# A change to a kernel

A Trainium2 kernel in raw Bass. Each change is traced through the code before it is run; then its result is given, and at the end why.

## The inputs

From the reference program:

~~~python
kernel_name = 'mk_decoder_postln_d2_seqx_r4_c6d460'
~~~

The reference program's inputs, by name, type and shape:

~~~text
x: float32 [4, 512, 512]
ctx_1024: float32 [4, 512, 256]
L0_attn_q_w: float32 [512, 512]
L0_attn_q_b: float32 [512]
L0_attn_k_w: float32 [512, 512]
L0_attn_k_b: float32 [512]
L0_attn_v_w: float32 [512, 512]
L0_attn_v_b: float32 [512]
L0_attn_o_w: float32 [512, 512]
L0_attn_o_b: float32 [512]
L0_xattn_in_proj_w: float32 [512, 256]
L0_xattn_conv_w: float32 [512, 1, 4]
L0_xattn_conv_b: float32 [512]
L0_xattn_x_proj_w: float32 [48, 512]
L0_xattn_dt_proj_w: float32 [512, 16]
L0_xattn_dt_proj_b: float32 [512]
L0_xattn_A_log: float32 [512, 16]
L0_xattn_D: float32 [512]
L0_ffn_w_fc: float32 [1280, 512]
L0_ffn_w_proj: float32 [512, 1280]
L1_attn_weight_qkv: float32 [768, 512]
L1_attn_weight_proj: float32 [512, 512]
L1_xattn_Wq: float32 [512, 2048]
L1_xattn_Wk: float32 [256, 2048]
L1_xattn_Wv: float32 [256, 2048]
L1_xattn_Wo: float32 [2048, 512]
L1_xattn_gq: float32 [128]
L1_xattn_gk: float32 [128]
L1_ffn_lut: float32 [16]
L1_ffn_gate_idx: int32 [1376, 512]
L1_ffn_up_idx: int32 [1376, 512]
L1_ffn_down_idx: int32 [512, 1376]
~~~

## The kernel

This version passes the check below. Parts that the changes do not touch are left out, as marked.

~~~python
from contextlib import ExitStack
import numpy as np
import concourse.bass as bass
from concourse import mybir
F32 = mybir.dt.float32
F32R = mybir.dt.float32r
I32 = mybir.dt.int32
U32 = mybir.dt.uint32
ALU = mybir.AluOpType
ACT = mybir.ActivationFunctionType
AX = mybir.AxisListType
P = 128
B, S, D = 4, 512, 512
KD = D // P
NT = S // P
# ... lines 16 to 26 left out
XH, XD = 16, 128
XI = XH * XD
F1 = 1376
KF1 = (F1 + P - 1) // P
FR1 = F1 - (KF1 - 1) * P
LUT = 16
NIDX = 3 * D * F1
# ... lines 34 to 40 stand in the diff
HR = 6
SBUF_END = 229344
LN_EPS = 1e-5
START = 1
STORED0 = 16
def after(c, per, k):
    return c * per + k
# ... lines 48 to 59 left out
def build(nc, io, stages=5):
# ... lines 61 to 64 left out
    wkv_dram = nc.dram_tensor("wkv_dram", [XH // 4, 2, P, 2 * KC * 4 * XD], F32).ap()
    kept = [nc.dram_tensor(f"x{n}_dram", [B, S, D], F32).ap() for n in range(1, 6)]
    with ExitStack() as ctx:
# ... lines 68 to 71 left out
        bank = [ctx.enter_context(nc.psum_tensor(f"bank{i}", [P, 512], F32)) for i in range(8)]
        sb = Space(nc, 16512)
        ident = sb("ident", [P, P])
        ones = sb("ones", [P, P])
        blockmask = sb("blockmask", [P, P])
        hmask = sb("hmask", [P, 4, H0])
        hexp = sb("hexp", [H0, D])
        xc = sb("xc", [P, 2, NT, D])
        xT_at = sb.at
# ... lines 81 to 89 stand in the diff
        passed = sem("passed")
        ones_set = sem("ones_set")
        x_loaded = [sem("x_loaded0"), sem("x_loaded1")]
        ln_sum = sem("ln_sum")
        ln_stats = sem("ln_stats")
        ln_moments = sem("ln_moments")
        ln_eps = sem("ln_eps")
        ln_rstd = sem("ln_rstd")
        ln_shift = sem("ln_shift")
        ln_out = sem("ln_out")
# ... lines 100 to 102 left out
        v_full = sem("v_full")
# ... lines 104 to 199 left out
        PER_A = [0, 4 + KF0, 16, len(TILES4) // B, 4 + KF1]
        RING = [2, 4, 4, 3, 4]
        PER_V = [0, 4, 4, 4 * XH + 4, KF1 + 4]
        PER_T = [8, 4, 4, 4, 4]
        A0, V0, T0 = ([sum(per[:n]) * B for n in range(6)] for per in (PER_A, PER_V, PER_T))
# ... lines 205 to 208 left out
        def hold(eng):
            eng.sem_inc(passed, 1)
        def ln_first(dve, T, k, free, psum, x, scalar=None):
# ... lines 212 to 222 left out
        def ln_pool(pool, T, k):
            pool.wait_ge(ln_moments, START + T + 1)
            hold(pool)
            pool.tensor_scalar(rstd[:, k, 1:2], mv[:, k, 1:2], LN_EPS, None, ALU.add).then_inc(ln_eps, 1)
            pool.wait_ge(ln_eps, START + T + 1)
            pool.tensor_tensor(rstd[:, k, 0:1], rstd[:, k, 1:2], mhalf[:, 0:1], ALU.pow).then_inc(ln_rstd, 1)
# ... lines 229 to 251 left out
        A = s1("A", [P, KI, NST])
# ... lines 253 to 321 left out
        s4 = Space(nc, shared_end)
        oT = s4("oT", [P, XH, S]); woh = s4("woh", [P, 2, D])
        oT_end = s4.at
        s5w = Space(nc, oT_end)
        v4 = s4("v4", [P, 2, NT, 4 * XD])
        kt4 = s4("kt4", [P, NT, 4 * XD])
        q_hi = s4("q_hi", [P, S], F32R); q_lo = s4("q_lo", [P, S], F32R)
        k_hi = s4("k_hi", [P, S], F32R); k_lo = s4("k_lo", [P, S], F32R)
        rq = s4("rq", [P, 2, 2, 4]); kss = s4("kss", [P, NT, 4])
        o_hi3 = Space(nc, s4.at)("o_hi3", [P, 2, S], F32R); o_lo3 = Space(nc, s4.at + 2 * 4 * S)("o_lo3", [P, 2, S], F32R)
        p4 = s4("p4", [P, NT, S])
# ... lines 333 to 338 stand in the diff
        ctx4 = s4("ctx4", [P, KC, S]); g2 = s4("g2", [P, 4]); lut = s4("lut_sb", [P, LUT])
        ctx_hi = s4("ctx_hi", [P, KC, S], F32R); ctx_lo = s4("ctx_lo", [P, KC, S], F32R)
        wxq = s4("wxq", [P, 2, KD, P])
        wxk = s4("wxk", [P, KC, 4 * XD]); wxk_s = s4("wxk_s", [P, 2, KC, 4 * XD], F32R)
        wxv = s4("wxv", [P, KC, 4 * XD]); wxv_s = s4("wxv_s", [P, 2, KC, 4 * XD], F32R)
        s3w = Space(nc, s4.at)
        wqkv = s3w("wqkv", [P, KD, QKV]); wpr = s3w("wpr", [P, KD, D])
        sq = s4("sq", [P, S]); kr = s4("kr", [P, S])
        x_hi3 = Space(nc, xT_at)("x_hi3", [P, KD, S], F32R); x_lo3 = s4("x_lo3", [P, KD, S], F32R)
        wxq_s = s4("wxq_s", [P, 2, 2, KD, P], F32R)
# ... lines 349 to 358 left out
        GROUPS = XH // 4
# ... lines 360 to 362 left out
        k_sum = sem("k_sum"); k_mean = sem("k_mean"); k_pow = sem("k_pow"); k_scaled = sem("k_scaled")
# ... lines 364 to 376 left out
        lut_step = sem("lut_step"); w_out = [sem("w_out0"), sem("w_out1")]; h5_ready = sem("h5_ready")
# ... lines 378 to 394 left out
        def _(sp):
# ... lines 396 to 470 left out
            if stages >= 4:
# ... lines 472 to 506 left out
                def back_wxkv(c, g):
                    if g:
                        sp.wait_ge(a_done, max(evicted4(c, "v", g - 1, 3), evicted4(c, "k", g - 1, 3)))
                    else:
                        sp.wait_ge(a_done, evicted4(c - 1, "k", GROUPS - 1, 3))
                    sp.wait_ge(wxv_stored, START + 16 * GROUPS)
                    sp.dma_start(wxv_s[:, :, :, :].rearrange("p e k n -> p (e k n)").bitcast(F32), wkv_dram[g, 0, :, :]).then_inc(wxv_back, 16)
                    sp.wait_ge(wxk_stored, START + 16 * GROUPS)
# ... lines 515 to 523 left out
                def load_idx(n):
                    if n >= 2:
                        sp.wait_ge(lut_step, START + 19 * (n - 1))
                    sp.dma_start(idx[:, n % 2, :], io["idx"][bass.ds(n, 1), :, :].rearrange("a p n -> p (a n)")).then_inc(idx_in[n % 2], 16)
                def store_unit(n):
                    sp.wait_ge(lut_step, START + 19 * (n + 1))
                    sp.dma_start(w_dram.rearrange("(u p n) -> u p n", p=P, n=UL)[bass.ds(n, 1), :, :]
                                 .rearrange("a p n -> p (a n)"), val[:, 4 * (n % 2), :]).then_inc(w_out[n % 2], 16)
# ... lines 532 to 536 left out
                for c in range(B):
                    for p in (c % 2,):
                        if c == 0:
                            sp.wait_ge(stored, STORED0 + 32 * B + 16 * (B - 1))
                            sp.wait_ge(ln_sum, START + T0[3] - 2 * 4)
                            sp.dma_start(xc[:, 0, 0:NT - 1, :], rows_of(kept[2], 0)[:, 0:NT - 1, :]).then_inc(x_first, 16)
                            sp.wait_ge(stored, STORED0 + 48 * B)
                            sp.dma_start(xc[:, 0, NT - 1:NT, :], rows_of(kept[2], 0)[:, NT - 1:NT, :]).then_inc(x_loaded[0], 16)
                            load_wxk(1)
                            load_wxv(1)
                        for hh in range(XH):
                            g, n = hh // 4, FIRST[c] + sum(LUTS[c][:hh // 4])
                            if hh % 4 == 0:
                                load_idx(n)
                                if g and LUTS[c][g - 1] == 2:
# ... lines 552 to 558 stand in the diff
                                    store_wxq(0)
                                    store_wxkv(0)
                                if hh + 1 < XH:
# ... lines 562 to 564 left out
                                if hh % 4 == 3 and hh // 4 + 1 < GROUPS:
                                    store_wxkv(hh // 4 + 1)
                                if hh % 4 == 3 and hh // 4 + 2 < GROUPS:
# ... lines 568 to 579 left out
                                back_wxkv(c + 1, 0)
                        if c == B - 1 and stages >= 5:
                            load_chunk(4, 0, 0, rows_of)
# ... lines 583 to 595 stand in the diff
            if stages >= 5:
                for c in range(1, B):
                    load_chunk(4, c, c % 2, rows_of)
            sp.wait_ge(stored, STORED0 + 16 * B * stages)
        @block.tensor
        def _(pe):
# ... lines 602 to 876 left out
            if stages >= 4:
# ... lines 878 to 898 left out
                def keys(c, g, tiles):
                    pe.wait_ge(ctx_split, START + c + 1)
                    if c:
                        pe.wait_ge(wxk_back, START + 16 * after(c - 1, GROUPS, g + 1))
# ... lines 903 to 909 left out
                def values(c, g):
                    pe.wait_ge(ctx_split, START + c + 1)
                    if c:
                        pe.wait_ge(wxv_back, START + 16 * after(c - 1, GROUPS, g + 1))
# ... lines 914 to 920 left out
                def turn_x(c, ks):
                    if c:
                        pe.wait_ge(x_loaded[c % 2], START + x_count(3, c // 2))
                    else:
                        pe.wait_ge(x_first, START + 32)
                        pe.wait_ge(ln_out, START + T0[2] + 4 * (B - 1) + 1)
                    for k in ks:
                        d = bank4(c, "x", k)
                        for t in range(NT):
                            x = xc[:, c % 2, t, :] if c or t < NT - 1 else xo[:, 0, :]
                            m = pe.transpose(d[:, t * P:(t + 1) * P], x[:, k * P:(k + 1) * P], ident[:, :])
                        m.then_inc(a_full, 1)
                def queries(c, hh):
# ... lines 934 to 939 left out
                    pe.wait_ge(x3_split, START + after(c, KD, KD))
                    d = bank4(c, "q", hh)
                    three4(d[:, :], [p for k in range(KD) for p in (
# ... lines 943 to 949 stand in the diff
                    m.then_inc(a_full, 1)
                def query_squares(c, hh):
                    ready4(c, "q", hh)
# ... lines 953 to 956 left out
                def scores(c, hh):
                    pe.wait_ge(q_split, START + after(c, XH, hh + 1))
                    pe.wait_ge(k_split, START + after(c, XH, hh + 1))
                    for t in range(NT):
                        if c and hh == 0:
                            pe.wait_ge(ln_sum, START + T0[3] + after(c - 1, 4, t + 1))
# ... lines 963 to 976 left out
                def out_rounded(c, hh):
                    pe.wait_ge(o_split, START + after(c, XH, hh + 1))
                    for t in range(NT):
# ... lines 980 to 983 left out
                        if hh == XH - 1:
                            m.then_inc(v_full, 1)
# ... lines 986 to 1094 left out
        def _(act):
# ... lines 1096 to 1176 left out
            for c in range(B):
                more = c + 1 < B
                for U in range(NU):
# ... lines 1180 to 1182 left out
                    for n in range(2):
                        G = 2 * (c * NU + U) + n
                        act.wait_ge(scanned, START + max(0, G - 1))
                        act.activation(bank[2 + n][:, :], dt[:, c % 2, et, :], ACT.Exp,
                                       scale=A[:, et, 2 * w + n:2 * w + n + 1]).then_inc(dA_ready, 1)
# ... lines 1188 to 1276 left out
            if stages >= 3:
# ... lines 1278 to 1295 left out
                def exps(c, b):
                    s = sce[:, b * H0:(b + 1) * H0, 0:b + 1]
                    act.wait_ge(sm_sub, START + after(c, B, b + 1))
                    act.activation(s, s, ACT.Exp, scale=float(HD) ** -0.5).then_inc(sm_exp, 1)
# ... lines 1300 to 1311 left out
                for c in range(B):
# ... lines 1313 to 1317 left out
                    if c == B - 1 and stages >= 4:
                        act.wait_ge(ctx4_loaded, START + 16)
                        act.activation(ctx_hi[:, :, :], ctx4[:, :, :], ACT.Copy).then_inc(ctx_rounded, 1)
                        act.wait_ge(wxk_loaded, START + 16)
                        act.activation(wxk_hi, wxk[:, :, :], ACT.Copy).then_inc(wxk_rounded, 1)
                        act.wait_ge(wxv_loaded, START + 16)
                        act.activation(wxv_hi, wxv[:, :, :], ACT.Copy).then_inc(wxv_rounded, 1)
# ... lines 1325 to 1336 left out
            if stages >= 4:
                act.wait_ge(stage_loaded[3], START + L0[3])
                for c in range(B):
                    for p in (c % 2,):
                        def got(*name):
# ... lines 1342 to 1350 stand in the diff
                        def x_rounded3(c, ks):
                            for k in ks:
                                bring(x_hi3[:, k, :], got(c, "x", k))
# ... lines 1354 to 1357 left out
                        def turned_keys(c, hh):
                            act.wait_ge(g2_ready, START + 1)
                            act.wait_ge(k_split, START + after(c, XH, hh))
                            bring(kr[:, :], got(c, "kT", hh), scale=g2[:, 2:3])
                            act.wait_ge(a_done, evicted4(c, "kT", hh))
                            act.activation(k_hi[:, :], kr[:, :], ACT.Copy).then_inc(k_rounded, 1)
                        def exps(hh):
                            for t in range(NT):
                                act.wait_ge(nmax_ready, START + after(c, 4 * XH, 4 * hh + t + 1))
                                act.activation(p4[:, t, :], bank[4 + t][:, :], ACT.Exp, bias=sm4[:, 4 + t:5 + t],
                                               scale=rq[:, hh % 2, 1, t:t + 1], accum_out=sm4[:, 8 + t:9 + t]).then_inc(p_exp, 1)
                        def round_wxq(n):
# ... lines 1370 to 1372 left out
                            act.activation(wxq_hi[:, n % 2, :, :], wxq[:, n % 2, :, :], ACT.Copy).then_inc(wxq_rounded, 1)
                        def round_wxk(n):
                            act.wait_ge(wxk_loaded, START + 16 * (n + 1))
                            act.wait_ge(wxk_stored, START + 16 * n)
                            act.activation(wxk_hi, wxk[:, :, :], ACT.Copy).then_inc(wxk_rounded, 1)
                        def round_wxv(n):
                            act.wait_ge(wxv_loaded, START + 16 * (n + 1))
                            act.wait_ge(wxv_stored, START + 16 * n)
                            act.activation(wxv_hi, wxv[:, :, :], ACT.Copy).then_inc(wxv_rounded, 1)
                        def round_ctx(n):
                            act.wait_ge(ctx4_loaded, START + 16 * (n + 1))
                            act.activation(ctx_hi[:, :, :], ctx4[:, :, :], ACT.Copy).then_inc(ctx_rounded, 1)
                        def round_out(hh):
# ... lines 1386 to 1389 left out
                            act.activation(o_hi3[:, hh % 2, :], oT[:, hh, :], ACT.Copy)
                            if hh == 0:
                                act.wait_ge(a_full, evicted4(c, "o", XH - 1))
                            act.activation(w_hi3[:, hh % 2, :], woh[:, hh % 2, :], ACT.Copy).then_inc(o_rounded, 1)
                        if c == 0:
                            act.wait_ge(v_full, START + V0[3])
                            round_wxq(0)
                            round_wxq(1)
                            keys(0, 0, range(NT))
                            values(0, 0)
                            x_rounded3(0, range(KD))
# ... lines 1401 to 1406 stand in the diff
                            if hh:
                                bring(oT[:, hh - 1, :], got(c, "o", hh - 1))
                            if c == 0 and hh + 2 < XH:
                                round_wxq(hh + 2)
                            if c == 0 and hh % 4 == 0 and hh // 4 + 1 < GROUPS:
                                round_wxv(hh // 4 + 1)
                            if c == 0 and hh % 4 == 1 and hh // 4 + 1 < GROUPS:
# ... lines 1414 to 1443 left out
                            values(c + 1, 0)
            if stages >= 5:
                act.wait_ge(a_done, START + A0[4])
# ... lines 1447 to 1453 stand in the diff
                    n, k = slices[j]
                    act.dma_start((wg, wu)[n][:, k, :], wd[n, :].rearrange("(k p n) -> p k n", p=P, n=F1)[:, k, :])\
                        .then_inc(slice_in[j % 2], 16)
# ... lines 1457 to 1463 left out
                for j, (n, k) in enumerate(slices):
# ... lines 1465 to 1467 left out
                    act.activation((wg_hi, wu_hi)[n][:, k, :], (wg, wu)[n][:, k, :], ACT.Copy).then_inc(w_rounded, 1)
# ... lines 1469 to 1472 left out
                for c in range(B):
                    for f, f0, fw in tiles(F1):
# ... lines 1475 to 1477 left out
                        if c == 0:
# ... lines 1479 to 1481 left out
                            act.activation(wdn_hi[0:fw, f, :], wdn[0:fw, f, :], ACT.Copy).then_inc(down_rounded, 1)
# ... lines 1483 to 1487 left out
                        elif c:
                            act.wait_ge(v_full, START + V0[4] + after(c, PER_V[4], 0))
                        act.activation(h5_hi[0:fw, f % HR5, :], h5[0:fw, f % 2, :], ACT.Copy).then_inc(h5_rounded, 1)
# ... lines 1491 to 1493 left out
        def _(dve):
            def norms(n, c, psum_of, x_of, dst_of, k0, v0, scalar=None, between=()):
                def first(t):
                    dve.wait_ge(v_full, START + V0[n] + after(c, PER_V[n], v0 + t + 1))
                    ln_first(dve, T0[n] + after(c, PER_T[n], k0 + t), t % 2, T0[n] + after(c, PER_T[n], max(0, k0 + t - 1)), psum_of(t), x_of(t), scalar)
                def last(t):
                    ln_last(dve, T0[n] + after(c, PER_T[n], k0 + t), t % 2, dst_of(t))
                first(0)
                for step in between:
                    step()
                for t in range(1, NT):
                    first(t)
                    last(t - 1)
                last(NT - 1)
# ... lines 1508 to 1532 left out
            def minus_rest(c, m):
                two = slice(2 * m, 2 * m + 2)
                dve.wait_ge(sp_p, START + after(c, 2, m + 1))
                dve.scalar_tensor_tensor(e_t[:, two, :], one_e[:, two, :], -1.0, e_t[:, two, :], ALU.add, ALU.subtract).then_inc(sp_s, 1)
            def logs_rest(c):
                dve.wait_ge(sp_l, START + c + 1)
                for m in range(2):
                    two = slice(2 * m, 2 * m + 2)
                    dve.tensor_tensor(e_t[:, two, :], one_e[:, two, :], e_t[:, two, :], ALU.subtract).then_inc(sp_a, 1)
            def add_relu(c):
                for m in range(2):
                    two = slice(2 * m, 2 * m + 2)
# ... lines 1545 to 1696 left out
            if stages >= 3:
                dve.wait_ge(stage_loaded[2], START + L0[2])
                for c in range(B):
                    for p in (c % 2,):
# ... lines 1701 to 1770 left out
                        elif stages >= 4:
                            dve.wait_ge(ctx_rounded, START + 1)
                            dve.tensor_tensor(ctx_lo[:, :, :], ctx4[:, :, :], ctx_hi[:, :, :], ALU.subtract).then_inc(ctx_split, 1)
                            dve.wait_ge(wxk_rounded, START + 1)
                            dve.tensor_tensor(wxk_lo, wxk[:, :, :], wxk_hi, ALU.subtract).then_inc(wxk_split, 1)
                            dve.wait_ge(wxv_rounded, START + 1)
                            dve.tensor_tensor(wxv_lo, wxv[:, :, :], wxv_hi, ALU.subtract).then_inc(wxv_split, 1)
                        first(3)
                        last(3)
            if stages >= 4:
                dve.wait_ge(stage_loaded[3], START + L0[3])
                dve.tensor_tensor(g2[:, 2:3], g2[:, 0:1], g2[:, 1:2], ALU.mult).then_inc(g2_ready, 1)
# ... lines 1783 to 1786 left out
                dve.wait_ge(lx_ready, START + 2)
                def masks(n):
                    r = n % 2
# ... lines 1790 to 1797 stand in the diff
                    dve.tensor_scalar(val[:, s, :].bitcast(U32), msk[:, 0, :].bitcast(U32), lx[:, j:j + 1], le[:, j:j + 1],
                                      ALU.bitwise_and, ALU.bitwise_xor).then_inc(lut_step, 1)
                def choose(s, m, other, n, done):
                    dve.wait_ge(lut_step, START + 19 * n + done)
                    hold(dve)
                    dve.copy_predicated(val[:, s, :], m, val[:, other, :]).then_inc(lut_step, 1)
                def first_pair(n):
                    s = 4 * (n % 2)
                    dve.wait_ge(w_out[n % 2], START + 16 * (n // 2))
                    dve.wait_ge(lut_step, START + 19 * n + 4)
                    entry(0, s)
                    entry(1, 1)
                    choose(s, msk[:, 1, :], 1, n, 6)
                def second_pair(n):
                    s = 4 * (n % 2)
                    entry(2, 2)
                    entry(3, 3)
                    choose(2, msk[:, 1, :], 3, n, 9)
                    choose(s, msk[:, 2, :], 2, n, 10)
                def third_pair(n):
                    dve.wait_ge(lut_step, START + 19 * n + 11)
                    entry(4, 1)
                    entry(5, 2)
                    choose(1, msk[:, 1, :], 2, n, 13)
                def fourth_pair(n):
                    s = 4 * (n % 2)
                    dve.wait_ge(lut_step, START + 19 * n + 14)
                    entry(6, 2)
                    entry(7, 3)
                    choose(2, msk[:, 1, :], 3, n, 16)
                    choose(1, msk[:, 2, :], 2, n, 17)
                    choose(s, idx[:, n % 2, :], 1, n, 18)
                def split_weights():
                    for k in range(KD):
                        dve.wait_ge(w_rounded, START + k + 1)
                        dve.tensor_tensor(wg_lo[:, k, :], wg[:, k, :], wg_hi[:, k, :], ALU.subtract).then_inc(gate_split, 1)
                    for k in range(KD):
                        dve.wait_ge(w_rounded, START + KD + k + 1)
                        dve.tensor_tensor(wu_lo[:, k, :], wu[:, k, :], wu_hi[:, k, :], ALU.subtract).then_inc(up_split, 1)
                def y_rest(c):
                    for k in range(KD):
                        dve.wait_ge(a_done, START + A0[4] + after(c, PER_A[4], k + 1))
                        dve.tensor_tensor(y_lo[:, k, :], bank[k][:, :], y_hi[:, k, :], ALU.subtract).then_inc(y_split, 1)
                for c in range(B):
                    for p in (c % 2,):
                        def key_norms(c, g, tiles):
# ... lines 1844 to 1850 stand in the diff
                                    dve.wait_ge(k_sum, START + max(0, m - 7))
                                    dve.scalar_tensor_tensor(rsum[:, m // 4 % 2, n * XD:(n + 1) * XD], v, 1.0 / XD, v, ALU.mult, ALU.mult,
                                                             accum_out=kss[:, t, n:n + 1]).then_inc(k_sum, 1)
# ... lines 1854 to 1862 stand in the diff
                            dve.tensor_scalar(rq[:, hh % 2, 0, :], bank[3][:, 0:4], 1.0 / XD, LN_EPS, ALU.mult, ALU.add).then_inc(rq_raw, 1)
                        def q_rest(c, hh):
                            dve.wait_ge(a_done, evicted4(c, "q", hh))
                            dve.tensor_tensor(q_lo[:, :], bank[TILES4[c, "q", hh] % 3][:, :], q_hi[:, :], ALU.subtract).then_inc(q_split, 1)
                        def k_rest(c, hh):
                            dve.wait_ge(k_rounded, START + after(c, XH, hh + 1))
                            dve.tensor_tensor(k_lo[:, :], kr[:, :], k_hi[:, :], ALU.subtract).then_inc(k_split, 1)
                        def wxq_rest(n):
                            dve.wait_ge(wxq_rounded, START + n + 1)
                            dve.tensor_tensor(wxq_lo[:, n % 2, :, :], wxq[:, n % 2, :, :], wxq_hi[:, n % 2, :, :], ALU.subtract).then_inc(wxq_split, 1)
                        def wxk_rest(n):
                            dve.wait_ge(wxk_rounded, START + n + 1)
                            dve.tensor_tensor(wxk_lo, wxk[:, :, :], wxk_hi, ALU.subtract).then_inc(wxk_split, 1)
                        def wxv_rest(n):
                            dve.wait_ge(wxv_rounded, START + n + 1)
                            dve.tensor_tensor(wxv_lo, wxv[:, :, :], wxv_hi, ALU.subtract).then_inc(wxv_split, 1)
                        def ctx_rest(n):
                            dve.wait_ge(ctx_rounded, START + n + 1)
                            dve.tensor_tensor(ctx_lo[:, :, :], ctx4[:, :, :], ctx_hi[:, :, :], ALU.subtract).then_inc(ctx_split, 1)
                        def x3_rest(c, ks):
                            for k in ks:
                                dve.wait_ge(a_done, evicted4(c, "x", k))
                                dve.tensor_tensor(x_lo3[:, k, :], bank[TILES4[c, "x", k] % 3][:, :], x_hi3[:, k, :], ALU.subtract).then_inc(x3_split, 1)
                        def out_rest(hh):
                            dve.wait_ge(o_rounded, START + after(c, XH, hh + 1))
                            dve.tensor_tensor(o_lo3[:, hh % 2, :], oT[:, hh, :], o_hi3[:, hh % 2, :], ALU.subtract)
                            dve.tensor_tensor(w_lo3[:, hh % 2, :], woh[:, hh % 2, :], w_hi3[:, hh % 2, :], ALU.subtract).then_inc(o_split, 1)
# ... lines 1890 to 1898 left out
                        for hh in range(XH):
                            for t in (0, 2):
                                n = 4 * hh + t
                                for e in range(2):
                                    dve.wait_ge(v_full, START + V0[3] + after(c, PER_V[3], n + e + 1))
                                    dve.tensor_reduce(sm4[:, t + e:t + e + 1], bank[4 + t + e][:, :], AX.X, ALU.max).then_inc(max_ready, 1)
# ... lines 1905 to 1907 left out
                                dve.scalar_tensor_tensor(sm4[:, 4 + t:6 + t], sm4[:, t:t + 2], -1.0, rq[:, hh % 2, 1, t:t + 2],
                                                         ALU.mult, ALU.mult).then_inc(nmax_ready, 2)
                            if hh % 4 == 3 and hh < XH - 1:
                                key_scale(c, hh // 4 + 1)
                            for t in (0, 2):
                                n = 4 * hh + t
                                dve.wait_ge(p_exp, START + after(c, 4 * XH, n + 2))
                                dve.reciprocal(sm4[:, 12 + t:14 + t], sm4[:, 8 + t:10 + t]).then_inc(rs_ready, 2)
                                dve.wait_ge(rs_ready, START + after(c, 4 * XH, n + 2))
                                for e in range(2):
                                    dve.tensor_scalar(p4[:, t + e, :], p4[:, t + e, :], sm4[:, 12 + t + e:13 + t + e], None, ALU.mult)\
                                        .then_inc(p_ready, 1)
                            g, n, two = hh // 4, FIRST[c] + sum(LUTS[c][:hh // 4]), LUTS[c][hh // 4] == 2
# ... lines 1921 to 1927 left out
                            if c == 0 and hh % 4 == 0 and hh // 4 + 1 < GROUPS:
                                wxv_rest(hh // 4 + 1)
                            if c == 0 and hh % 4 == 1 and hh // 4 + 1 < GROUPS:
# ... lines 1931 to 2000 stand in the diff
                        for f, f0, fw in tiles(F1):
                            dve.wait_ge(a_done, START + A0[4] + after(c, PER_A[4], 4 + f + 1))
                            dve.wait_ge(v_full, START + V0[4] + after(c, PER_V[4], f + 1))
                            dve.tensor_tensor(h5[0:fw, f % 2, :], bank[2 + f % 2][0:fw, :], sg[0:fw, f % 2, :], ALU.mult).then_inc(h5_ready, 1)
                            if c == 0:
                                dve.wait_ge(down_rounded, START + f + 1)
                                dve.tensor_tensor(wdn_lo[0:fw, f, :], wdn[0:fw, f, :], wdn_hi[0:fw, f, :], ALU.subtract)\
                                    .then_inc(down_split, 1)
                            dve.wait_ge(h5_rounded, START + after(c, KF1, f + 1))
                            dve.tensor_tensor(h5_lo[0:fw, f % HR5, :], h5[0:fw, f % 2, :], h5_hi[0:fw, f % HR5, :], ALU.subtract)\
# ... lines 2011 to 2014 left out
                        norms(4, c, lambda t: bank[4 + t][:, :], lambda t: xc[:, p, t, :], lambda t: xo[:, t, :], 0, KF1)
        @block.gpsimd
        def _(pool):
            def store_chunk(n, c):
                view = places_of if n == 2 else rows_of
                pool.wait_ge(ln_out, START + T0[n] + after(c, PER_T[n], PER_T[n]))
                pool.dma_start(view(kept[n] if n + 1 < stages else out, c), xo[:, :, :]).then_inc(stored, 16)
# ... lines 2022 to 2026 left out
            def inputs(c, et):
# ... lines 2028 to 2031 left out
                pool.tensor_tensor(du[:, et, :], dt[:, c % 2, et, :], u[:, et, :], ALU.mult).then_inc(du_ready, 1)
            def input_of(c, U):
# ... lines 2034 to 2041 left out
                pool.tensor_tensor(h[:, G % HR, :, :], du[:, et:et + 1, :].to_broadcast([P, 2, S]),
                                   Bb[:, w % 2, :, :], ALU.mult).then_inc(dBu_ready, 1)
# ... lines 2044 to 2072 left out
            def values_of(c, b):
                for a in range(1, b + 1):
# ... lines 2075 to 2077 left out
                    pool.tensor_tensor(pv[:, m % 2, :, :, :], weight(b, a),
                                       part(c, a, (QPK + 1) * HD, 1).to_broadcast([P, KVH, QPK, HD]), ALU.mult).then_inc(pv_ready, 1)
# ... lines 2080 to 2100 left out
            def key_rms(c, g):
                for t in range(NT):
                    pool.wait_ge(k_sum, START + 4 * after(c, 16, 4 * g + t + 1))
                    hold(pool)
                    pool.tensor_scalar(kss[:, t, :], kss[:, t, :], LN_EPS, None, ALU.add).then_inc(k_mean, 1)
                    pool.wait_ge(k_mean, START + after(c, 16, 4 * g + t + 1))
                    pool.tensor_tensor(kss[:, t, :], kss[:, t, :], mhalf[:, 0:4], ALU.pow).then_inc(k_pow, 1)
            def query_rms(c, hh):
                r = rq[:, hh % 2]
                pool.wait_ge(rq_raw, START + after(c, XH, hh + 1))
                pool.tensor_tensor(r[:, 0, :], r[:, 0, :], mhalf[:, 0:4], ALU.pow).then_inc(rq_one, 1)
                pool.wait_ge(rq_one, START + after(c, XH, hh + 1))
                hold(pool)
                pool.tensor_scalar(r[:, 1, :], r[:, 0, :], float(XD) ** -0.5, None, ALU.mult).then_inc(rq_pow, 1)
            def cross(c):
                if c == 0:
# ... lines 2117 to 2122 stand in the diff
                        key_rms(c, hh // 4 + 1)
                if c + 1 < B:
# ... lines 2125 to 2132 stand in the diff
                        attention(c)
                    continue
                if n == 3:
# ... lines 2136 to 2138 left out
                with pool.Fori(0, B // 2) as i:
                    for p in range(2):
                        c = 2 * i + p
                        for t in range(NT):
                            ln_pool(pool, T0[n] + after(c, PER_T[n], t), t % 2)
                        store_chunk(n, c)
# ... lines 2145 to 2177 left out
~~~

## The check

Each version is built for the chip and then run in the instruction-level simulator with its race detector on. The run must end, and the outputs must be finite and agree with the reference within bounds. A version can fail by a data race, a semaphore race, a deadlock, NaN or inf, wrong values, a read of memory that it has not written, or a refusal by the build. The simulator fills memory that was never written with NaN and refuses most reads of bytes that still belong to an earlier tile.

## Change 1, to the kernel above

~~~diff
--- before.py
+++ after.py
@@ -34,7 +34,7 @@
 UNITS = B * XH // 2
 UL = NIDX // UNITS // P
 HR5 = 3
-LUTS = ((2, 1, 2, 1), (2, 2, 2, 2), (2, 2, 2, 1), (2, 2, 2, 2))
+LUTS = ((1, 1, 1, 2), (2, 2, 2, 2), (2, 2, 2, 2), (2, 2, 2, 2))
 LATE = (1, 1, 1, 0)
 FIRST = [sum(sum(g) for g in LUTS[:c]) + sum(LATE[:c]) for c in range(B + 1)]
 DN = ((0, 4), (4, 8), (8, KF1 - 1), (KF1 - 1, KF1))
@@ -81,9 +81,9 @@
         xT = sb("xT", [P, KD, S])
         xo = sb("xo", [P, NT, D])
         rsum = sb("rsum", [P, 2, D])
-        st6 = sb("st6", [P, 2, 8])
-        mv = sb("mv", [P, 2, 2])
-        rstd = sb("rstd", [P, 2, 4])
+        st6 = sb("st6", [P, 4, 8])
+        mv = sb("mv", [P, 4, 2])
+        rstd = sb("rstd", [P, 4, 4])
         mhalf = sb("mhalf", [P, 16])
         shared_end = sb.at
         consts_in = sem("consts_in")
@@ -333,6 +333,7 @@
         w_hi3 = Space(nc, s4.at)("w_hi3", [P, 2, D], F32R); w_lo3 = Space(nc, s4.at + 2 * 4 * D)("w_lo3", [P, 2, D], F32R)
         pT = s4("pT", [P, NT, S])
         sm4 = s4("sm4", [P, 16])
+        SHIFT3 = 8 * B - 4
         lx = s4("lx", [P, LUT // 2], U32); le = s4("le", [P, LUT // 2], U32)
         idx = s4("idx", [P, 2, UL], I32); msk = s4("msk", [P, 3, UL], I32); val = s4("val", [P, 5, UL])
         early_at = s4.at
@@ -552,7 +553,7 @@
                                     store_unit(n - 1)
                                 if LUTS[c][g] == 2:
                                     load_idx(n + 1)
-                            if hh % 4 == 2:
+                            if hh % 4 == (2 if c and hh < XH - 4 else 3):
                                 store_unit(n)
                             if c == 0:
                                 if hh == 0:
@@ -583,13 +584,13 @@
                         n = FIRST[c] + sum(LUTS[c])
                         for hh in range(2):
                             load_wo(c, hh)
-                        if LUTS[c][3] == 2:
+                        if c == B - 1:
                             store_unit(n - 1)
                         for m in range(n, FIRST[c + 1]):
                             load_idx(m)
                         for hh in range(2, XH):
-                            if hh == 11 and n + 1 < FIRST[c + 1]:
-                                store_unit(n)
+                            if hh == 8 and c < B - 1:
+                                store_unit(n - 1)
                             load_wo(c, hh)
                         if n < FIRST[c + 1]:
                             store_unit(FIRST[c + 1] - 1)
@@ -943,7 +944,7 @@
                         (wxq_hi[:, hh % 2, k, :], x_hi3[:, k, :]), (wxq_lo[:, hh % 2, k, :], x_hi3[:, k, :]),
                         (wxq_hi[:, hh % 2, k, :], x_lo3[:, k, :]))], a_full)
                 def turn_keys(c, hh):
-                    pe.wait_ge(k_scaled, START + after(c, 16, 4 * (hh // 4) + 4))
+                    pe.wait_ge(k_scaled, START + after(c, 4 * XH, 4 * hh + 4))
                     d = bank4(c, "kT", hh)
                     for t in range(NT):
                         m = pe.transpose(d[:, t * P:(t + 1) * P], kt4[:, t, (hh % 4) * P:(hh % 4 + 1) * P], ident[:, :])
@@ -1342,9 +1343,17 @@
                             act.wait_ge(a_full, evicted4(*name))
                             return bank[TILES4[name] % 3][:, :]
                         def keys(c, g, tiles):
-                            act.wait_ge(k_scaled, START + after(c, 16, 4 * g))
+                            act.wait_ge(k_scaled, START + after(c, 4 * XH, 16 * g))
                             for t in tiles:
                                 bring(kt4[:, t, :], got(c, "k", g, t))
+                        def key_scale(c, hh):
+                            act.wait_ge(k_scaled, START + after(c, 4 * XH, 4 * hh))
+                            for t in range(NT):
+                                v = kt4[:, t, (hh % 4) * XD:(hh % 4 + 1) * XD]
+                                act.activation(v, v, ACT.Copy, scale=kss[:, t, hh % 4:hh % 4 + 1]).then_inc(k_scaled, 1)
+                        def last3(c, t):
+                            act.wait_ge(ln_shift, START + SHIFT3 + after(c, NT, t + 1))
+                            act.activation(xo[:, t, :], xo[:, t, :], ACT.Identity, scale=rstd[:, t, 0:1], bias=rstd[:, t, 2:3]).then_inc(ln_out, 1)
                         def values(c, g):
                             for t in range(NT):
                                 bring(v4[:, g % 2, t, :], got(c, "v", g, t))
@@ -1401,6 +1410,10 @@
                             queries(0, 0)
                             turned_keys(0, 0)
                         for hh in range(XH):
+                            if c and 1 <= hh <= NT:
+                                last3(c - 1, hh - 1)
+                            if hh % 4 != 3:
+                                key_scale(c, hh + 1)
                             exps(hh)
                             if hh + 1 < XH:
                                 queries(c, hh + 1)
@@ -1447,7 +1460,7 @@
                 for n in range(2):
                     act.wait_ge(w_out[n], START + 16 * UNITS // 2)
                 act.wait_ge(p_ready, START + B * 4 * XH)
-                act.wait_ge(k_scaled, START + B * 16)
+                act.wait_ge(k_scaled, START + B * 4 * XH)
                 wd = w_dram.rearrange("(m n) -> m n", m=3)
                 slices = [(n, k) for n in range(2) for k in range(KD)]
                 def load_slice(j):
@@ -1790,8 +1803,10 @@
                     dve.wait_ge(idx_in[r], START + 16 * (n // 2 + 1))
                     dve.wait_ge(lut_step, START + 19 * n)
                     dve.tensor_scalar(msk[:, 0, :], idx[:, r, :], 31, 31, ALU.logical_shift_left, ALU.arith_shift_right).then_inc(lut_step, 1)
-                    for b in (1, 2):
-                        dve.tensor_scalar(msk[:, b, :], idx[:, r, :], 1 << b, None, ALU.bitwise_and).then_inc(lut_step, 1)
+                    dve.tensor_scalar(msk[:, 1, :], idx[:, r, :], 2, None, ALU.bitwise_and).then_inc(lut_step, 1)
+                def masks_rest(n):
+                    r = n % 2
+                    dve.tensor_scalar(msk[:, 2, :], idx[:, r, :], 4, None, ALU.bitwise_and).then_inc(lut_step, 1)
                     dve.wait_ge(lut_step, START + 19 * n + 3)
                     dve.tensor_scalar(idx[:, r, :], idx[:, r, :], 8, None, ALU.bitwise_and).then_inc(lut_step, 1)
                 def entry(j, s):
@@ -1844,7 +1859,7 @@
                             for t in tiles:
                                 dve.wait_ge(a_done, evicted4(c, "k", g, t))
                                 dve.wait_ge(k_mean, START + after(c, 16, max(0, 4 * g + t - 3)))
-                                dve.wait_ge(ln_out, START + T0[3] + after(c if g else max(0, c - 1), 4, 0))
+                                dve.wait_ge(ln_out, START + T0[3])
                                 for n in range(4):
                                     m = after(c, 4 * 16, 16 * g + 4 * t + n)
                                     v = kt4[:, t, n * XD:(n + 1) * XD]
@@ -1854,9 +1869,8 @@
                         def key_scale(c, g):
                             for t in range(NT):
                                 dve.wait_ge(k_pow, START + after(c, 16, 4 * g + t + 1))
-                                v = kt4[:, t, :].rearrange("p (n d) -> p n d", d=XD)
-                                dve.tensor_tensor(v, v, kss[:, t, :].rearrange("p (n a) -> p n a", a=1).to_broadcast([P, 4, XD]),
-                                                  ALU.mult).then_inc(k_scaled, 1)
+                                v = kt4[:, t, 0:XD]
+                                dve.tensor_scalar(v, v, kss[:, t, 0:1], None, ALU.mult).then_inc(k_scaled, 1)
                         def query_mean(c, hh):
                             dve.wait_ge(rq_full, START + after(c, XH, hh + 1))
                             dve.wait_ge(p_exp, START + after(c, 4 * XH, max(0, 4 * hh - 4)))
@@ -1931,70 +1945,103 @@
                                 wxk_rest(hh // 4 + 1)
                             if hh % 4 == 0:
                                 masks(n)
-                                first_pair(n)
-                            if g < GROUPS - 1:
+                                masks_rest(n)
+                            if g == GROUPS - 1:
+                                if hh % 4 == 0:
+                                    first_pair(n)
+                                if hh % 4 == 1:
+                                    second_pair(n)
+                                if hh % 4 == 2:
+                                    third_pair(n)
+                                if hh % 4 == 3:
+                                    fourth_pair(n)
+                                    masks(n + 1)
+                                    masks_rest(n + 1)
+                                    first_pair(n + 1)
+                                if hh % 4 == 3 and c == B - 1:
+                                    second_pair(n + 1)
+                                    third_pair(n + 1)
+                                    fourth_pair(n + 1)
+                            elif two:
+                                if hh % 4 == 0:
+                                    first_pair(n)
                                 if hh % 4 == 1:
                                     second_pair(n)
                                     third_pair(n)
                                     fourth_pair(n)
-                                if hh % 4 == 1 and two:
                                     masks(n + 1)
-                                if hh % 4 == 2 and two:
+                                if hh % 4 == 2:
+                                    masks_rest(n + 1)
                                     first_pair(n + 1)
                                     second_pair(n + 1)
                                     third_pair(n + 1)
-                                if hh % 4 == 3 and two:
+                                if hh % 4 == 3:
                                     fourth_pair(n + 1)
                             else:
                                 if hh % 4 == 1:
+                                    first_pair(n)
                                     second_pair(n)
                                     third_pair(n)
                                 if hh % 4 == 2:
                                     fourth_pair(n)
-                                if hh % 4 == 2 and two:
-                                    masks(n + 1)
-                                if hh % 4 == 3 and two:
-                                    first_pair(n + 1)
-                                    second_pair(n + 1)
-                                    third_pair(n + 1)
-                                    fourth_pair(n + 1)
                             if hh % 4 == 2 and hh // 4 < 3:
                                 key_norms(c, hh // 4 + 1, range(NT))
-                            if hh == 12 and c + 1 < B:
+                            if hh == 13 and c + 1 < B:
                                 ctx_rest(c + 1)
                         if c < B - 1:
                             n = FIRST[c] + sum(LUTS[c])
                             for hh in range(XH):
                                 out_rest(hh)
+                                if hh == 0:
+                                    second_pair(n - 1)
                                 if hh == 1:
                                     x3_rest(c + 1, (0, 1))
                                 if hh == 2:
                                     x3_rest(c + 1, (2, 3))
-                                if 3 <= hh < 7:
-                                    key_norms(c + 1, 0, (hh - 3,))
-                                if hh == 7:
+                                if hh == 3:
+                                    third_pair(n - 1)
+                                if hh == 5:
+                                    fourth_pair(n - 1)
+                                if 4 <= hh < 8:
+                                    key_norms(c + 1, 0, (hh - 4,))
+                                if hh == 8:
                                     masks(n)
-                                if hh == 8:
+                                    masks_rest(n)
+                                if hh == 9:
                                     key_scale(c + 1, 0)
-                                if hh == 9:
+                                if hh == 10:
                                     first_pair(n)
-                                if hh == 10:
-                                    second_pair(n)
                                 if hh == 11:
                                     q_rest(c + 1, 0)
                                 if hh == 12:
-                                    third_pair(n)
+                                    second_pair(n)
                                 if hh == 13:
                                     k_rest(c + 1, 0)
                                     query_mean(c + 1, 0)
                                 if hh == 14:
+                                    third_pair(n)
+                                if hh == 15:
                                     fourth_pair(n)
                         if c == B - 1 and stages >= 5:
                             split_weights()
                             dve.wait_ge(v_full, START + V0[4])
                             y_rest(0)
                         dve.wait_ge(stored, STORED0 + 48 * B + 16 * c)
-                        norms(3, c, lambda t: bank[4 + t][:, :], lambda t: xc[:, p, t, :], lambda t: xo[:, t, :], 0, 4 * XH)
+                        T = T0[3] + after(c, PER_T[3], 0)
+                        for t in range(NT):
+                            dve.wait_ge(v_full, START + V0[3] + after(c, PER_V[3], 4 * XH + t + 1))
+                            dve.tensor_tensor(xo[:, t, :], bank[4 + t][:, :], xc[:, p, t, :], ALU.add).then_inc(ln_sum, 1)
+                        for t in range(NT):
+                            dve.wait_ge(ln_sum, START + T + t + 1)
+                            dve.bn_stats(st6[:, t, 0:6], xo[:, t, :]).then_inc(ln_stats, 1)
+                            dve.wait_ge(ln_stats, START + T + t + 1)
+                            hold(dve)
+                            dve.bn_aggr(mv[:, t, :], st6[:, t, 0:6]).then_inc(ln_moments, 1)
+                        if c == B - 1:
+                            for t in range(NT):
+                                dve.wait_ge(ln_rstd, START + T + t + 1)
+                                dve.tensor_scalar(xo[:, t, :], xo[:, t, :], mv[:, t, 0:1], rstd[:, t, 0:1],
+                                                  ALU.subtract, ALU.mult).then_inc(ln_out, 1)
             if stages >= 5:
                 for c in range(B):
                     for p in (c % 2,):
@@ -2117,6 +2164,8 @@
                     key_rms(0, 0)
                     query_rms(0, 0)
                 for hh in range(XH):
+                    if hh == NT + 1 and c:
+                        store_chunk(3, c - 1)
                     if hh:
                         query_rms(c, hh)
                     if hh % 4 == 3 and hh < XH - 1:
@@ -2125,8 +2174,18 @@
                     key_rms(c + 1, 0)
                     query_rms(c + 1, 0)
                 for t in range(NT):
-                    ln_pool(pool, T0[3] + after(c, PER_T[3], t), t % 2)
-                store_chunk(3, c)
+                    T = T0[3] + after(c, PER_T[3], t)
+                    pool.wait_ge(ln_moments, START + T + 1)
+                    hold(pool)
+                    pool.tensor_scalar(rstd[:, t, 1:2], mv[:, t, 1:2], LN_EPS, None, ALU.add).then_inc(ln_eps, 1)
+                    pool.wait_ge(ln_eps, START + T + 1)
+                    pool.tensor_tensor(rstd[:, t, 0:1], rstd[:, t, 1:2], mhalf[:, 0:1], ALU.pow).then_inc(ln_rstd, 1)
+                    if c + 1 < B:
+                        pool.wait_ge(ln_rstd, START + T + 1)
+                        hold(pool)
+                        pool.tensor_scalar(rstd[:, t, 2:3], mv[:, t, 0:1], rstd[:, t, 0:1], -1.0, ALU.mult, ALU.mult).then_inc(ln_shift, 1)
+                if c == B - 1:
+                    store_chunk(3, c)
             for n in range(1, min(stages, 5)):
                 if n == 2:
                     for c in range(B):
~~~

### Trace

1. The diff, hunk by hunk.
- `LUTS` is redistributed.
- `st6`, `mv`, `rstd` get four slots.
- `SHIFT3 = 8 * B - 4` is new.
- SP: the places of `store_unit`.
- PE: `turn_keys` counts `k_scaled` at 4 per head.
- ACT: new `key_scale` (in place on `kt4`, scalar `kss`) and `last3` (in place on `xo`, scalars from `rstd`); the final `k_scaled` count becomes `B * 4 * XH`.
- DVE: `masks` is split; `key_norms` waits on `ln_out` differently; `key_scale` does only head 4g; the pairs are rescheduled; `ctx_rest` moves to hh 13; the stage-3 norm runs through `xo`, not `rsum`.
- Pool: `store_chunk(3, c - 1)` moves into the next chunk; `rstd[:, t, 2:3]` and `ln_shift` are added.

2. Unit numbers. UNITS = 4·16/2 = 32. The new sums are 5, 8, 8, 8 with `LATE` 1, 1, 1, 0, so `FIRST` = 0, 6, 15, 24, 32. The total is still 32, and each `w_out` reaches 16·16.

3. Steps per unit. `masks` 2, `masks_rest` 2, entries 8, chooses 1+2+1+3 = 7, in all 19. `masks_rest` waits `19 * n + 3`, so all three readers of idx have ended before idx is overwritten. `first_pair` waits 19n+4. Counts agree.

4. Does each unit run its pieces once and in order?
- c=0, g=0 (one unit): masks at hh 0, three pairs at hh 1, fourth at hh 2.
- A double group, g<3: fourth(n) and `masks(n + 1)` at hh%4==1, rest and three pairs at 2, fourth at 3.
- g=3: fourth(n), then both mask halves and first(n+1) at hh 15. For c<3, `second_pair(n - 1)` at out 0, third at 3, fourth at 5, where n-1 is that same unit since every `LUTS[c][3]` is 2. The late unit runs masks at 8 to fourth at 15. For c=3 the remaining pairs run at hh 15.

Each next `masks` finds its unit predecessor finished.

5. Can SP and DVE block each other? c=0: `store_unit(0)` at SP hh 3 needs DVE hh 2. At hh 12 `load_idx(4)` waits 57, unit 2, done at DVE hh 10. At hh 15 `store_unit(3)` needs fourth(3), whose idx is loaded. `first_pair(4)` needs `w_out[0]` at START+32, units 0 and 2, stored at hh 3 and 11. Out phase: `load_idx(5)` waits 76, unit 3. `store_unit(4)` precedes `load_wo(0, 8)` and needs DVE out 5 only, which uses tiles already requested. `first_pair(5)` at out 10 needs units 1 and 3 stored: yes.
A middle trip, c=1, n=6: `load_idx(7)` waits 114, unit 5, finished at out 15. Last, c=3: `store_unit(31)` comes after two `load_wo` and needs hh 15. No cycle in the printed lines; lines 562 to 579 are left out.

6. Two engines now raise `k_scaled`. Can a wait be met by the wrong ones? Head 4g: DVE, 4. Heads 4g+1 to 4g+3: ACT, 4 each, each after `START + after(c, 4 * XH, 4 * hh)`. For head 1 of chunk 0 that is 4, all of DVE's. DVE's head 4 follows `k_pow`, which follows `key_norms`, which follows `a_done` for keys of group 1, which ACT brings only past `k_scaled` at 16. So the increments form one chain. PE's wait for head 15 is 64, and the last count is 256, agreeing with `B * 4 * XH`.

7. Does `key_norms` of group g+1 overwrite `kss` while ACT still scales head 4g+3 with it? It waits `evicted4(c, "k", g, t)`, and those evictions wait 16(g+1) on `k_scaled`, which includes that head. Same chain guards `kt4`. ACT's first read of `kss` follows DVE's four increments, each behind `k_pow` for its t, so all four tiles are powered. PE reads other heads' disjoint columns.

8. Where do ACT's keys stand in its loop? The call lies in lines left out. The DVE reads group g+1 at hh%4==2, and ACT scales head 4g+3 at the top of that same iteration, ahead of `turned_keys` for it. The next tile of keys must follow that transposition anyway, so a wait for 16(g+1) is attainable. The exact call cannot be seen.

9. The new norm. DVE writes `xo` with `ln_sum`, waits it before `bn_stats`, and waits `ln_stats` before `bn_aggr`. Is `xo` free? `stored` at STORED0 + 48B + 16c means chunk c-1 has been stored, and that store waits on `ln_out` for all four tiles. It also protects `mv` and `rstd`: Pool's reads of `mv` precede `ln_shift`, and the reads of `rstd` by `last3(c - 1, ·)` precede `ln_out`. The operands are one PSUM bank and one SBUF tile, legal for VectorE.

10. `last3(c-1, t)` waits `ln_shift` at START + 28 + 4(c-1) + t + 1. Pool raises it after `ln_rstd`, with `rstd[:, t, 2:3]` = -mean·rstd, so Identity gives (x - mean)·rstd. Base 28 equals 4B + 4(B-1), which fits two earlier stages with one last chunk omitted; the increments are in left-out lines. A base that disagreed would hang or run early, but nothing printed contradicts it. Pool's three operands are in SBUF, legal.

11. Does Pool's store at hh 5 close a cycle? It needs ACT at hh 4, hence exps to hh 3. Pool has by then done `query_rms` to hh 4 and `key_rms(c, 1)` at hh 3. The ln operations of chunk c-1 precede its loop. ACT at hh 1 therefore finds `ln_shift` coming. DVE's `stored` wait is at the end of chunk c. Open.

12. `ln_out` also has two raisers: ACT for c<3, DVE for c=3. DVE's come after chunk 2's store, which needs all of ACT's. One order only.

13. `rsum`: stage 3 no longer uses it as LN input, so `key_norms` needs only stage 2 finished, `START + T0[3]`. Stage 4's writes to it follow DVE's waits on `k_pow`, which follow `k_sum`. The Trainium skill warns that same-engine waits are often required; these have them.

14. Space grows 64+0+32 = 96 bytes per partition. The total cannot be formed because sizes are left out. `ctx_rest` at hh 13 needs ACT's rounding; PE's consumer is not printed, a residual risk of deadlock if it precedes scores of hh 13.

15. Forecast: no fault follows from the printed lines. The riskiest new access is ACT's read of `kss` and in-place write of `kt4`; it is closed by `act.wait_ge(k_scaled, START + after(c, 4 * XH, 16 * g))` in `keys`. What remains is unseen: the `ln_shift` base, PE's place for the context, and the space.

Verdict before the run: it passes the check (chance of passing: 77 in 100).

### Result

The version passed the check. It also gave the right result on a Trainium2 chip.

## Why change 1 passed

A near version failed with a data race:

~~~text
RaceCondition: Single-core race (core 0)
WRITE(st4_137) without proper synchronization with prior op WRITE(wdn_167) that updates down_loaded0 to 17, but this WRITE only waited on down_loaded0 >= 0. The prior op is SDMA packets on HWDGE queue of Activation (qActDynamicHW) engines 0,1,2,3,4,5,6,7,8,9,10,11,12,13,14,15 (#12 on engine 0).
Prior Instruction I-16841 : ACT DMACopy out=[dt.float32@wdn_167_set:[[5632, 128], [512, 4], [1, 512]]] in=[dt.float32@w_dram_set+1409024:[[512, 128], [65536, 4], [1, 512]]] queue=qActDynamicHW mode=Copy oob_is_err=True cce_op=AluOpType.bypass single_packet=False ant_dge_precooked=True  update:S[down_loaded0]+=16
[cut]
~~~

From that version to this one (the hunks that bear on the fault; one other is left out):

~~~diff
--- before.py
+++ after.py
@@ -82,7 +82,7 @@
         xo = sb("xo", [P, NT, D])
         rsum = sb("rsum", [P, 2, D])
-        st6 = sb("st6", [P, 2, 8])
-        mv = sb("mv", [P, 2, 2])
-        rstd = sb("rstd", [P, 2, 4])
+        st6 = sb("st6", [P, 4, 8])
+        mv = sb("mv", [P, 4, 2])
+        rstd = sb("rstd", [P, 4, 4])
         mhalf = sb("mhalf", [P, 16])
         shared_end = sb.at
@@ -333,5 +333,5 @@
         w_hi3 = Space(nc, s4.at)("w_hi3", [P, 2, D], F32R); w_lo3 = Space(nc, s4.at + 2 * 4 * D)("w_lo3", [P, 2, D], F32R)
         pT = s4("pT", [P, NT, S])
-        sm4 = s4("sm4", [P, 16]); st4 = s4("st4", [P, NT, 8]); mv4 = s4("mv4", [P, NT, 2]); rstd4 = s4("rstd4", [P, NT, 4])
+        sm4 = s4("sm4", [P, 16])
         SHIFT3 = 8 * B - 4
         lx = s4("lx", [P, LUT // 2], U32); le = s4("le", [P, LUT // 2], U32)
@@ -2034,12 +2034,12 @@
                         for t in range(NT):
                             dve.wait_ge(ln_sum, START + T + t + 1)
-                            dve.bn_stats(st4[:, t, 0:6], xo[:, t, :]).then_inc(ln_stats, 1)
+                            dve.bn_stats(st6[:, t, 0:6], xo[:, t, :]).then_inc(ln_stats, 1)
                             dve.wait_ge(ln_stats, START + T + t + 1)
                             hold(dve)
-                            dve.bn_aggr(mv4[:, t, :], st4[:, t, 0:6]).then_inc(ln_moments, 1)
+                            dve.bn_aggr(mv[:, t, :], st6[:, t, 0:6]).then_inc(ln_moments, 1)
                         if c == B - 1:
                             for t in range(NT):
                                 dve.wait_ge(ln_rstd, START + T + t + 1)
-                                dve.tensor_scalar(xo[:, t, :], xo[:, t, :], mv4[:, t, 0:1], rstd4[:, t, 0:1],
+                                dve.tensor_scalar(xo[:, t, :], xo[:, t, :], mv[:, t, 0:1], rstd[:, t, 0:1],
                                                   ALU.subtract, ALU.mult).then_inc(ln_out, 1)
             if stages >= 5:
@@ -2178,11 +2178,11 @@
                     pool.wait_ge(ln_moments, START + T + 1)
                     hold(pool)
-                    pool.tensor_scalar(rstd4[:, t, 1:2], mv4[:, t, 1:2], LN_EPS, None, ALU.add).then_inc(ln_eps, 1)
+                    pool.tensor_scalar(rstd[:, t, 1:2], mv[:, t, 1:2], LN_EPS, None, ALU.add).then_inc(ln_eps, 1)
                     pool.wait_ge(ln_eps, START + T + 1)
-                    pool.tensor_tensor(rstd4[:, t, 0:1], rstd4[:, t, 1:2], mhalf[:, 0:1], ALU.pow).then_inc(ln_rstd, 1)
+                    pool.tensor_tensor(rstd[:, t, 0:1], rstd[:, t, 1:2], mhalf[:, 0:1], ALU.pow).then_inc(ln_rstd, 1)
                     if c + 1 < B:
                         pool.wait_ge(ln_rstd, START + T + 1)
                         hold(pool)
-                        pool.tensor_scalar(rstd4[:, t, 2:3], mv4[:, t, 0:1], rstd4[:, t, 0:1], -1.0, ALU.mult, ALU.mult).then_inc(ln_shift, 1)
+                        pool.tensor_scalar(rstd[:, t, 2:3], mv[:, t, 0:1], rstd[:, t, 0:1], -1.0, ALU.mult, ALU.mult).then_inc(ln_shift, 1)
                 if c == B - 1:
                     store_chunk(3, c)
~~~

The easiest place to break was the home of the new four-slot statistics. For the last chunk, stage-5 work runs before the stage-4 norm: DVE calls `split_weights()` and `y_rest(0)`, then reaches `dve.bn_stats(st6[:, t, 0:6], xo[:, t, :])`. ACT starts stage-5 loads once `a_done` has reached `START + A0[4]` and `w_out`, `p_ready` and `k_scaled` are full, and none of these counts the norm. So anything allocated from `s4` above `oT_end` may already belong to stage 5.

The near version put `st4`, `mv4` and `rstd4` in `s4`, behind `sm4`. Its message names both sides: the prior op I-16841, an ACT DMA writing `wdn`, and a WRITE of `st4_137` that waited only on `down_loaded0 >= 0`. Likely this is the last chunk's `bn_stats`. `mv4` and `rstd4` share the placement, but no run names them.

This version widens `st6 = sb("st6", [P, 4, 8])`, `mv` and `rstd` ahead of `shared_end`, and `s4 = Space(nc, shared_end)` begins above them. In the kernel before the change, the two-slot tiles stood there too. Reuse across chunks is closed by `dve.wait_ge(stored, STORED0 + 48 * B + 16 * c)`. The deciding rule, that a write to bytes that a DMA also writes needs synchronization with that DMA, comes from the message; the placement comes from the code.

The trace in hindsight. The forecast was right. Steps 6, 7 and 9 carried it: the `k_scaled` chain up to 256, and the `stored` wait over `xo`, `mv` and `rstd`. The gap is placement: step 14 counts the 96 added bytes but never asks which region they lie in, though `split_weights()` stands ahead of the last norm. Steps 5, 8, 10 and 14 rested on left-out lines. The passing run settles, for the simulator, the `ln_shift` base of 28, the `store_chunk(3, c - 1)` for which step 11 found no closed cycle, the space, and the move of `ctx_rest` to 13; the separate chip run also gave the right result.

To carry over. When a norm gets new scratch tiles in a kernel that overlays stages, check whether the next stage's loads can start before the scratch's last read or write, and whether the tile lies in the shared region or the overlaid one.
